# A change to a kernel

A Trainium2 kernel in raw Bass. Each change is traced through the code before it is run; then its result is given, and at the end why.

## The inputs

From the reference program:

~~~python
kernel_name = 'mk_adaln_ffn_d1_seqx_r2_9873a9'
~~~

The reference program's inputs, by name, type and shape:

~~~text
x: float32 [8, 512, 2048]
itok_B_3_7: int32 [8]
L0_cond_A: float32 [8, 2048, 16]
L0_cond_B: float32 [8, 16, 2048]
L0_ffn_weight: float32 [2048, 2048]
L0_ffn_bias: float32 [2048]
L0_ffn_gate_w: float32 [8, 2048]
L0_ffn_in_channel_scale: float32 [8, 2048]
L0_ffn_out_channel_scale: float32 [8, 2048]
~~~

## The kernel

This version passes the check below. Lines that stand in the diff are not repeated here, as marked.

~~~python
from contextlib import ExitStack
import concourse.bass as bass
from concourse import mybir
P = 128
F32 = mybir.dt.float32
F16 = mybir.dt.float16
BF16 = mybir.dt.bfloat16
I32 = mybir.dt.int32
ALU = mybir.AluOpType
ACT = mybir.ActivationFunctionType
AX = mybir.AxisListType
def adaln_ffn(nc, x, ids, lora_a, lora_b, weight, bias, gate_w, ics, ocs, out):
    NB, S, H = x.shape
    NA, O, R = lora_a.shape
    E = gate_w.shape[0]
    C = H // P
    T = S // P
    QW = 512
    Q = O // QW
# ... lines 20 to 25 stand in the diff
    WT = O // P
# ... lines 27 to 32 stand in the diff
    a_v = lora_a.rearrange("a (p c) r -> a p (c r)", c=C)
    w_v = weight.rearrange("(w p) h -> w p h", p=P)
    gate_v = gate_w.rearrange("e (p c) -> p e c", c=C)
    ics_v = ics.rearrange("e (p c) -> p e c", c=C)
    with ExitStack() as ctx:
        def sb(name, shape, dt):
            return ctx.enter_context(nc.sbuf_tensor(name, shape, dt))
        def ps(name, shape, dt):
            return ctx.enter_context(nc.psum_tensor(name, shape, dt))
        def sem(name):
            return ctx.enter_context(nc.semaphore(name))
# ... lines 44 to 57 stand in the diff
        rT = sb("r_T", [K2, 2, T, P], BF16)
        work = sb("work", [P, (OSB + 2) * QW], F32)
        oscale = work[:, 0:OSB * QW].rearrange("p (n q) -> p n q", n=OSB)
        scaled = work[:, OSB * QW:(OSB + 2) * QW].rearrange("p (n q) -> p n q", n=2)
        sgn = work[:, 0:H].bitcast(F16).rearrange("p (n h) -> p n h", n=2)
        bsel = m
        acols = bc[:].rearrange("p c b w -> p (c b w)")[:, 0:C * P].rearrange("p (c n) -> p c n", c=C)
        ident = sb("ident", [P, P], F32)
        ident16 = sb("ident16", [P, P], F16)
        identb = sb("identb", [P, P], BF16)
        rw = sb("b_to_weights", [P, NB, BW], F32)
        ga = sb("gate_a", [P, E], F32)
        diag = sb("batch_diag", [P, NB], F32)
        absmax = sb("absmax", [P, NB + 1], F32)
        allmax = sb("allmax", [P, NB + 1], F32)
        pow2 = sb("pow2", [P, NB + 1], F32)
        upscale = sb("upscale", [P, NB + 1], F32)
        unscale = sb("unscale", [P, NB], F32)
        unow = sb("unscale_now", [P, 2], F32)
        idrow = sb("id_row", [1, NB], I32)
        bxl = sb("bx_logits", [P, T, BW], F32)
        mx = sb("logit_max", [P, T], F32)
        ex = sb("exps", [P, T, E], F32)
        sm = sb("exp_sum", [P, T], F32)
        rs = sb("exp_sum_inv", [P, T], F32)
        rt = sb("routing", [P, T, E], F32)
# ... lines 84 to 98 stand in the diff
               psOs[:].bitcast(F16).rearrange("p (c n) -> p c n", c=HALF)]
        ids_in = sem("ids_in")
        small_in = sem("small_in")
        bias_in = sem("bias_in")
        ocs_in = sem("ocs_in")
        a_in = sem("a_in")
        b_in = sem("b_in")
# ... lines 106 to 117 stand in the diff
        scale_ok = sem("scale_ok")
        ascaled = sem("a_scaled")
        bcmm_done = sem("bcmm_done")
        bc_ok = sem("bc_ok")
        sign_ok = sem("sign_ok")
        wtr_done = sem("wtr_done")
        wt_ok = sem("wt_ok")
        bcur_ok = sem("bcur_ok")
        gfull_ok = sem("gfull_ok")
        ghigh_ok = sem("ghigh_ok")
        glow_ok = sem("glow_ok")
# ... lines 129 to 134 stand in the diff
        exp_in = sem("exp_in")
        exp_ok = sem("exp_ok")
        rp_ok = sem("rp_ok")
        pr_done = sem("pr_done")
        pT_ok = sem("pT_ok")
        rT_ok = sem("rT_ok")
        pre_done = sem("pre_done")
        os_done = sem("os_done")
        oscale_ok = sem("oscale_ok")
        mul_done = sem("mul_done")
# ... lines 145 to 153 stand in the diff
            def at(self, per, c):
                if isinstance(self.j, int):
                    return per * (2 * self.j + self.par) + c
                return self.j * (2 * per) + (per * self.par + c)
            def half(self, per, c):
                return self.j * per + c
        def steps(eng, body):
            with eng.Fori(0, NB // 2 - 1) as j:
                body(Step(j, 0), True, True)
                body(Step(j, 1), True, True)
            body(Step(NB // 2 - 1, 0), True, False)
            body(Step(NB // 2 - 1, 1), False, False)
        @block.sync
        def _(sp):
            def load_x(b, par, q, who):
# ... lines 169 to 186 stand in the diff
            def body(k, ahead, ahead2):
                b = k.at(1, 0)
                src_out = out_v[b] if isinstance(b, int) else out_v[bass.ds(b, 1)].rearrange("b p t h -> (b p) t h")
                def reload(q):
                    b2 = k.at(1, 2)
                    src = x_v[b2] if isinstance(b2, int) else x_v[bass.ds(b2, 1)].rearrange("b p t h -> (b p) t h")
                    sp.wait_ge(stored[k.par][q], k.half(16, 16))
                    load_x(b2, k.par, q, src)
                for q in range(Q):
                    sp.wait_ge(out_ok, k.at(UN, T * (q + 1)))
                    sp.dma_start(src_out[:, :, q * QW:(q + 1) * QW],
                                 xb[:, k.par, :, q * QW:(q + 1) * QW]).then_inc(stored[k.par][q], 16)
                    if ahead2 and q >= 1:
                        reload(q - 1)
                if ahead2:
                    reload(Q - 1)
            steps(sp, body)
            for par in range(2):
                for q in range(Q):
                    sp.wait_ge(stored[par][q], 16 * (NB // 2))
        @block.gpsimd
        def _(pool):
            nc.gpsimd.memset(ident[:], 0.0).then_inc(ident_ok, 1)
            pool.wait_ge(ident_ok, 1)
            nc.gpsimd.affine_select(out=ident[:], in_=ident[:], compare_op=ALU.not_equal, fill=1.0, base=0,
                                    pattern=[[-1, P]], channel_multiplier=1).then_inc(ident_ok, 1)
# ... lines 213 to 223 stand in the diff
            nc.gpsimd.tensor_tensor(asel[:].rearrange("p b c r -> p b (c r)"),
                                    asel[:].rearrange("p b c r -> p b (c r)"),
                                    upscale[:, 0:NB].unsqueeze(2).broadcast_to([P, NB, C * R]),
                                    ALU.mult).then_inc(ascaled, 1)
            pool.wait_ge(ascaled, 2)
            def g_full(b, par, grp, gate_count):
                a = asel[:, b] if isinstance(b, int) else asel[:, bass.ds(b, 1)].rearrange("p b c r -> p (b c) r")
                a = a[:, grp * CQ:(grp + 1) * CQ, :].unsqueeze(3).broadcast_to([P, CQ, R, E])
                for c in range(CQ):
                    cc = grp * CQ + c
                    i = nc.gpsimd.tensor_tensor(gtmp[:, grp % 2, c].rearrange("p (r e) -> p r e", e=E), a[:, c],
                                                icss[:, :, cc].unsqueeze(1).broadcast_to([P, R, E]), ALU.mult)
# ... lines 236 to 246 stand in the diff
                    if 4 * b + grp == 1:
                        pool.wait_ge(bc_ok, C // 2)
                        take_weights(0, 0)
                        take_weights(1, 1)
# ... lines 251 to 257 stand in the diff
                    q, t = divmod(s, T)
                    if s == 0:
                        pool.wait_ge(xtr_done, k.at(UN, UN))
                    xs = xb[:, k.par, t, q * QW:(q + 1) * QW]
                    nc.gpsimd.tensor_tensor(xs, xs, biasb[:, q * QW:(q + 1) * QW], ALU.add).then_inc(xbias_ok, 1)
                    if ahead2 and t == 1:
                        pool.wait_ge(glow_ok, k.at(Q, 2 * Q + q - 1))
                        g_full(k.at(1, 2), k.par, q, None)
            steps(pool, body)
        @block.scalar
        def _(act):
            act.dma_start(idrow[:], ids.rearrange("(a b) -> a b", a=1)).then_inc(ids_in, 16)
            act.dma_start(gate[:], gate_v).then_inc(small_in, 16)
            act.dma_start(icss[:], ics_v).then_inc(small_in, 16)
            act.dma_start(ofull, ocs).then_inc(ocs_in, 16)
            act.wait_ge(ids_in, 16)
            for b in range(NB):
                a = act.value_load(idrow[0:1, b:b + 1], min_val=0, max_val=NA - 1)
                act.dma_start(asel[:, b].rearrange("p c r -> p (c r)"),
# ... lines 277 to 290 stand in the diff
                    act.wait_ge(pre_done, used)
                nc.scalar.activation(m[:, q * QW:(q + 1) * QW], psM[:, q % 2, :], ACT.Copy, scale=unow[:, par:par + 1]).then_inc(m_ok, 1)
            def exps(count):
                act.wait_ge(exp_in, count)
                nc.scalar.activation(ex[:], ex[:], ACT.Exp).then_inc(exp_ok, 1)
            def evac_r(par, count, used):
                act.wait_ge(pr_done, count)
                if used is not None:
                    act.wait_ge(os_done, used)
                nc.scalar.activation(rT[:, par], psR[0:K2], ACT.Copy).then_inc(rT_ok, 1)
            for w in range(WT):
                act.wait_ge(w_in[w % 4], 16 * (w // 4 + 1))
# ... lines 303 to 321 stand in the diff
                for s in range(UN):
                    q, t = divmod(s, T)
                    act.wait_ge(os_done, k.at(UN, s + 1))
                    act.wait_ge(mul_done, k.at(UN, s + 1))
# ... lines 326 to 332 stand in the diff
                            act.wait_ge(m_done, k.at(Q, Q))
                        g_high(k.par, q)
                    if ahead:
                        if s == SOFT:
                            exps(k.at(1, 2))
                        if s == PTR:
                            evac_r(1 - k.par, k.at(1, 2), k.at(UN, 1))
                        if t == 3:
                            evac_m(1 - k.par, q, k.at(Q, Q + q + 1), k.at(UN, s + 1))
            steps(act, body)
# ... lines 343 to 360 stand in the diff
            V.tensor_reduce(diag[:], ident[:].rearrange("p (b r) -> p b r", r=R), AX.X, ALU.add).then_inc(prep, 1)
# ... lines 362 to 379 stand in the diff
                dve.wait_ge(bcmm_done, c // 2 + 1)
                V.tensor_copy(bc[:, c:c + 2].rearrange("p c b w -> p c (b w)"),
                              psM[:, (c // 2) % 2, 0:2 * NB * BW].rearrange("p (c n) -> p c n", c=2)).then_inc(bc_ok, 1)
            def g_low(par, grp, count):
                dve.wait_ge(ghigh_ok, count)
# ... lines 385 to 396 stand in the diff
                                    ALU.subtract).then_inc(exp_in, 1)
                if part == 1:
                    dve.wait_ge(exp_ok, b(1, 1))
                    link(V.tensor_reduce(sm[:], ex[:], AX.X, ALU.add), 3)
                    link(V.reciprocal(rs[:], sm[:]), 4)
                    link(V.tensor_tensor(rt[:], ex[:], rs[:].unsqueeze(2).broadcast_to([P, T, E]), ALU.mult), 5)
                    V.tensor_tensor(pn[:], bxl[:, :, 0:R].unsqueeze(3).broadcast_to([P, T, R, E]),
                                    rt[:].unsqueeze(2).broadcast_to([P, T, R, E]), ALU.mult).then_inc(rp_ok, 1)
                if part == 2:
                    for i in range(PARTS):
                        src = rt if i == 0 else rd
                        for jj in range(PARTS):
                            ins = V.tensor_copy(rparts[:, :, i, jj, :], src[:])
                            if i == PARTS - 1:
                                if jj == PARTS - 1:
                                    ins.then_inc(rp_ok, 1)
                            elif jj == 0:
                                ins.then_inc(chain, 1)
                        if i < PARTS - 1:
                            dve.wait_ge(chain, b(CH, 6 + 2 * i))
                            link(V.tensor_tensor(rd[:], src[:], rparts[:, :, i, 0, :], ALU.subtract), 7 + 2 * i)
            def evac_p(par, count, used):
                dve.wait_ge(pr_done, count)
# ... lines 420 to 432 stand in the diff
            evac_p(0, 1, None)
            def body(k, ahead, ahead2):
                for s in range(UN):
                    q, t = divmod(s, T)
                    n = s % 2
                    dve.wait_ge(pre_done, k.at(UN, s + 1))
                    dve.wait_ge(oscale_ok, k.at(UN, s + 1))
                    V.tensor_tensor(scaled[:, n], psPre[:], oscale[:, s % OSB], ALU.mult).then_inc(mul_done, 1)
                    dve.wait_ge(mul_done, k.at(UN, s + 3))
                    dve.wait_ge(xbias_ok, k.at(UN, s + 1))
                    xs = xb[:, k.par, t, q * QW:(q + 1) * QW]
                    V.tensor_tensor(xs, xs, scaled[:, n], ALU.add).then_inc(out_ok, 1)
                    if ahead2 and t == 3:
# ... lines 446 to 451 stand in the diff
                            evac_p(1 - k.par, k.at(1, 2), k.at(UN, 1))
            for i in range(OSB):
                V.memset(mx[:, i:i + 1], 0.0).then_inc(mul_done, 1)
            steps(dve, body)
        @block.tensor
# ... lines 457 to 481 stand in the diff
                for c in range(t * CQ, (t + 1) * CQ):
                    for part in range(2):
                        i = mm(psM[:, q % 2, :], g[:, par, part, c, :], wt[:, c, q * QW:(q + 1) * QW],
                               start=(c == 0 and part == 0), stop=(c == C - 1 and part == 1))
                if t == T - 1:
                    i.then_inc(m_done, 1)
            def transpose_pr(ready):
                pe.wait_ge(rp_ok, ready)
                for t in range(T):
                    nc.tensor.transpose(psP[:, t, :], pn[:, t].rearrange("p r e -> p (r e)"), ident[:])
# ... lines 492 to 497 stand in the diff
                i = mm(psP[:, 0, 0:E], acols[:, c, :], gate[:, :, c], start=(c == 0), stop=(c == C - 1))
            i.then_inc(ga_done, 1)
            pe.wait_ge(b_in, 16 * NB)
            pe.wait_ge(rw_ok, 2)
            for c in range(C):
                if c >= 4 and c % 2 == 0:
                    pe.wait_ge(bc_ok, c // 2 - 1)
                i = mm(psM[:, (c // 2) % 2, (c % 2) * NB * BW:(c % 2 + 1) * NB * BW], bsel[:, c * P:(c + 1) * P],
# ... lines 506 to 534 stand in the diff
                    q, t = divmod(s, T)
                    sl = slice(q * QW, (q + 1) * QW)
                    if s == 0:
                        pe.wait_ge(pT_ok, k.at(1, 1))
                    if t == 0:
                        pe.wait_ge(m_ok, k.at(Q, q + 1))
                    pe.wait_ge(mul_done, k.at(UN, s + 2))
                    mm(psPre[:], pT[:, k.par, t, :], m[:, sl], start=True, stop=True).then_inc(pre_done, 1)
                    if s == 0:
                        pe.wait_ge(rT_ok, k.at(1, 1))
# ... lines 545 to 560 stand in the diff
            steps(pe, body)
_INS = ['x', 'itok_B_3_7', 'L0_cond_A', 'L0_cond_B', 'L0_ffn_weight', 'L0_ffn_bias', 'L0_ffn_gate_w',
        'L0_ffn_in_channel_scale', 'L0_ffn_out_channel_scale']
def kernel(**inputs):
    import numpy as _np
    import concourse.bacc as _bacc
    from concourse import mybir as _mybir
    from concourse.bass_utils import run_bass_kernel_spmd as _run
    nc = _bacc.Bacc("TRN2", target_bir_lowering=False, num_devices=1, dynamic_dma_scratch_size=1024)
    arrays, args = {}, []
    for name in _INS:
        a = _np.ascontiguousarray(inputs[name])
        arrays[f"in_{name}_dram"] = a
        args.append(nc.dram_tensor(f"in_{name}_dram", a.shape, _mybir.dt.from_np(a.dtype), kind="ExternalInput").ap())
    shape = inputs['x'].shape
    args.append(nc.dram_tensor("out_0_dram", shape, _mybir.dt.float32, kind="ExternalOutput").ap())
    adaln_ffn(nc, *args)
    r = _run(nc, [arrays], core_ids=[0])
    return r.results[0]["out_0_dram"]
~~~

## The check

Each version is built for the chip and then run in the instruction-level simulator with its race detector on. The run must end, and the outputs must be finite and agree with the reference within bounds. A version can fail by a data race, a semaphore race, a deadlock, NaN or inf, wrong values, a read of memory that it has not written, or a refusal by the build. The simulator fills memory that was never written with NaN and refuses most reads of bytes that still belong to an earlier tile. The race detector takes semaphore waits and drains, with what follows from them, as order. Queue order serves between TensorE's matmuls and transposes, except in the row-tile case below; on another engine it does not order a compute instruction's write after an earlier compute instruction's read, whatever the distance. It also counts as data races, when nothing orders them, two engines on one PSUM bank and 32-partition quadrant, reads included; two matmuls from different row tiles of one tiling mode into one bank and quadrant; and two Pool instructions in which different Q7 cores both read or both write the same 16 partitions, the cores being counted from each operand's start partition. A wait on an engine's compute instruction covers its earlier compute instructions. Most reads of SBUF or PSUM bytes last written under another tensor's name are refused, padding included.

## Change 1, to the kernel above

~~~diff
--- before.py
+++ after.py
@@ -20,6 +20,7 @@
     CQ = C // Q
     RE = R * E
     BW = R + E
+    CT = 32
     PARTS = 3
     K2 = PARTS * PARTS * E
     UN = Q * T
@@ -27,6 +28,7 @@
     HALF = C // 2
     OSB = 2
     XTB = 4
+    assert CQ * CT == P and BW <= CT and XTB == CQ
     assert RE == P and NB * R == P and H == O and Q * CQ == C and CQ == T == 4 and NB == 8
     x_v = x.rearrange("b (t p) h -> b p t h", p=P)
     out_v = out.rearrange("b (t p) h -> b p t h", p=P)
@@ -44,14 +46,14 @@
         wt = sb("sign_w_T", [P, C, O], F16)
         xb = sb("x_rows", [P, 2, T, H], F32)
         bc = sb("bx_logit_weights", [P, C, NB, BW], F32)
-        bcur = sb("bx_logit_weights_now", [P, 2, C, BW], F32)
+        bcur = sb("bx_logit_weights_now", [P, 2, C, CT], F32)
         asel = sb("a_selected", [P, NB, C, R], F32)
         icss = sb("in_scale_scaled", [P, E, C], F32)
         gate = sb("gate_cols", [P, E, C], F32)
         g = sb("g_parts", [P, 2, 2, C, RE], F16)
         gtmp = sb("g_full", [P, 2, CQ, RE], F32)
         m = sb("m_rows", [P, O], F32)
-        xT = sb("x_T", [P, XTB, CQ, P], F32)
+        xT = sb("x_T", [P, XTB, T, P], F32)
         biasb = sb("bias_rows", [P, O], F32)
         oparts = sb("out_scale_stack", [K2, O], BF16)
         pT = sb("p_T", [P, 2, T, P], F32)
@@ -84,15 +86,19 @@
         rd = sb("routing_rest", [P, T, E], F32)
         rparts = sb("routing_parts", [P, T, PARTS, PARTS, E], BF16)
         pn = sb("p_rows", [P, T, R, E], F32)
-        op16 = g[0:E].rearrange("p a b c n -> p (a b c n)")[:, 0:PARTS * O].bitcast(BF16).rearrange(
-            "p (i o) -> p i o", i=PARTS)
-        ofull = xT[0:E, :, :, :].rearrange("p n c q -> p (n c q)")
+        ofull = biasb[0:E, :]
+        op16 = [g[0:E, 1, 0].rearrange("p c n -> p (c n)").bitcast(BF16),
+                g[0:E, 1, 1].rearrange("p c n -> p (c n)").bitcast(BF16),
+                pT[0:E].rearrange("p a t n -> p (a t n)").bitcast(BF16)]
+        accs = pn[:].rearrange("p t r e -> p (t r e)")
+        fold = sb("tile_fold", [P, BW], F32)
         psM = ps("ps_m", [P, 2, QW], F32)
         psT = ps("ps_x_T", [P, 2, QW], F32)
         psPre = ps("ps_pre", [P, QW], F32)
         psOs = ps("ps_oscale", [P, QW], F32)
         psP = ps("ps_p_T", [P, T, P], F32)
         psS = ps("ps_small", [P, QW], F32)
+        psA = psP[:].rearrange("p t n -> p (t n)")
         acc = psS[:, 0:T * BW].rearrange("p (t w) -> p t w", t=T)
         psR = psS[:, QW // 2:QW].bitcast(BF16).rearrange("p (t n) -> p t n", t=T)
         psW = [psPre[:].bitcast(F16).rearrange("p (c n) -> p c n", c=HALF),
@@ -106,12 +112,15 @@
         w_in = [sem(f"w_in{i}") for i in range(4)]
         x_in = [[sem(f"x_in{i}_{q}") for q in range(Q)] for i in range(2)]
         stored = [[sem(f"stored{i}_{q}") for q in range(Q)] for i in range(2)]
+        osplit = sem("osplit")
         ostack_in = sem("ostack_in")
         ident_ok = sem("ident_ok")
         opart_ok = sem("opart_ok")
         max_ok = sem("max_ok")
         allmax_ok = sem("allmax_ok")
         acols_ok = sem("acols_ok")
+        bcur_zero = sem("bcur_zero")
+        fold_ok = sem("fold_ok")
         ga_done = sem("ga_done")
         prep = sem("prep")
         rw_ok = sem("rw_ok")
@@ -129,6 +138,8 @@
         xtr_done = sem("xtr_done")
         xT_ok = sem("xT_ok")
         bx_done = sem("bx_done")
+        acc_ok = sem("acc_ok")
+        fold_done = sem("fold_done")
         m_done = sem("m_done")
         m_ok = sem("m_ok")
         chain = sem("chain")
@@ -145,9 +156,10 @@
         xbias_ok = sem("xbias_ok")
         out_ok = sem("out_ok")
         block = ctx.enter_context(nc.Block())
-        UNITS = [[2 * s, 2 * s + 1] if s < 6 else [s + 6] if s < 10 else [] for s in range(UN)]
-        SOFT = 10
-        PTR = 13
+        UNITS = [[2 * s, 2 * s + 1] if 2 * s < C else [] for s in range(UN)]
+        FOLD = C // 2
+        SOFT = FOLD + 1
+        PTR = SOFT + 3
         class Step:
             def __init__(self, j, par):
                 self.j, self.par = j, par
@@ -169,18 +181,20 @@
                 return sp.dma_start(xb[:, par, :, q * QW:(q + 1) * QW],
                                     who[:, :, q * QW:(q + 1) * QW]).then_inc(x_in[par][q], 16)
             for w in range(WT):
+                if w == 2:
+                    sp.wait_ge(a_in, 16)
                 if w >= 4:
                     sp.wait_ge(sign_ok, w - 3)
                 sp.dma_start(xb[:, 1, w % 4, :], w_v[w]).then_inc(w_in[w % 4], 16)
-                if w % 4 == 3:
+                if w % 4 == 0:
                     load_x(0, 0, w // 4, x_v[0])
-                if w == 3:
+                if w == 8:
                     sp.wait_ge(opart_ok, 3)
                     for i in range(PARTS):
                         for jj in range(PARTS):
                             row = (i * PARTS + jj) * E
-                            src = op16[:, jj, :]
-                            sp.dma_start(oparts[row:row + E, :], src).then_inc(ostack_in, 16)
+                            sp.dma_start(oparts[row:row + E, :], op16[jj]).then_inc(ostack_in, 16)
+                    sp.dma_start(biasb[:], bias.rearrange("(a o) -> a o", a=1).broadcast_to([P, O])).then_inc(bias_in, 16)
             sp.wait_ge(sign_ok, WT)
             for q in range(Q):
                 load_x(1, 1, q, x_v[1])
@@ -213,11 +227,18 @@
             pool.wait_ge(ident_ok, 2)
             nc.gpsimd.tensor_copy(ident16[:], ident[:]).then_inc(ident_ok, 1)
             nc.gpsimd.tensor_copy(identb[:], ident[:]).then_inc(ident_ok, 1)
-            pool.wait_ge(a_in, 16 * NB)
-            nc.gpsimd.tensor_copy(acols.rearrange("p c (b r) -> p b c r", b=NB), asel[:]).then_inc(acols_ok, 1)
+            nc.gpsimd.memset(bcur[:], 0.0).then_inc(bcur_zero, 1)
+            for jj in range(CQ):
+                sl = slice(jj * CT, jj * CT + BW)
+                if jj == 0:
+                    nc.gpsimd.tensor_copy(fold[:], ident[:, sl]).then_inc(fold_ok, 1)
+                else:
+                    pool.wait_ge(fold_ok, jj)
+                    nc.gpsimd.tensor_tensor(fold[:], fold[:], ident[:, sl], ALU.add).then_inc(fold_ok, 1)
             pool.wait_ge(max_ok, 2)
             nc.gpsimd.partition_all_reduce(allmax[:], absmax[:], P, bass.bass_isa.ReduceOp.max).then_inc(allmax_ok, 1)
             pool.wait_ge(scale_ok, 1)
+            pool.wait_ge(acols_ok, 1)
             pool.wait_ge(ga_done, 1)
             nc.gpsimd.tensor_tensor(icss[:], icss[:], upscale[:, NB:NB + 1].unsqueeze(2).broadcast_to([P, E, C]),
                                     ALU.mult).then_inc(ascaled, 1)
@@ -236,11 +257,13 @@
                 i.then_inc(gfull_ok, 1)
             def take_weights(b, par):
                 src = bc[:, :, b, :] if isinstance(b, int) else bc[:, :, bass.ds(b, 1), :].rearrange("p c b w -> p c (b w)")
-                nc.gpsimd.tensor_copy(bcur[:, par], src).then_inc(bcur_ok, 1)
+                nc.gpsimd.tensor_copy(bcur[:, par, :, 0:BW], src).then_inc(bcur_ok, 1)
                 u = unscale[:, b:b + 1] if isinstance(b, int) else unscale[:, bass.ds(b, 1)]
                 nc.gpsimd.tensor_copy(unow[:, par:par + 1], u).then_inc(bcur_ok, 1)
             for b in range(2):
                 for grp in range(Q):
+                    if b == 1 and grp == 0:
+                        pool.wait_ge(ostack_in, 16 * K2 // E)
                     if 4 * b + grp >= 2:
                         pool.wait_ge(glow_ok, 4 * b + grp - 1)
                     g_full(b, b % 2, grp, None)
@@ -251,7 +274,7 @@
             pool.wait_ge(bias_in, 16)
             def body(k, ahead, ahead2):
                 if ahead2:
-                    pool.wait_ge(bx_done, k.at(UN, UN))
+                    pool.wait_ge(bx_done, k.at(Q, Q))
                     pool.wait_ge(m_ok, k.at(Q, Q))
                     take_weights(k.at(1, 2), k.par)
                 for s in range(UN):
@@ -277,14 +300,13 @@
                               a_v[bass.ds(a, 1)].rearrange("a p n -> (a p) n")).then_inc(a_in, 16)
                 act.dma_start(bsel[b * R:(b + 1) * R, :],
                               lora_b[bass.ds(a, 1)].rearrange("a r i -> (a r) i")).then_inc(b_in, 16)
-            act.dma_start(biasb[:], bias.rearrange("(a o) -> a o", a=1).broadcast_to([P, O])).then_inc(bias_in, 16)
             def g_high(par, grp):
                 nc.scalar.activation(g[:, par, 0, grp * CQ:(grp + 1) * CQ, :], gtmp[:, grp % 2], ACT.Copy).then_inc(ghigh_ok, 1)
             def evac_x(u, count, tr, free):
                 act.wait_ge(xtr_done, tr)
                 if free is not None:
                     act.wait_ge(bx_done, free)
-                nc.scalar.activation(xT[:, u % XTB], psT[:, u % 2, :].rearrange("p (c n) -> p c n", c=CQ), ACT.Copy).then_inc(xT_ok, 1)
+                nc.scalar.activation(xT[:, u % XTB], psT[:, u % 2, :].rearrange("p (t n) -> p t n", t=T), ACT.Copy).then_inc(xT_ok, 1)
             def evac_m(par, q, count, used):
                 act.wait_ge(m_done, count)
                 if used is not None:
@@ -303,19 +325,19 @@
                 if w >= 2:
                     act.wait_ge(wtr_done, 2 * (w - 1))
                 nc.scalar.activation(sgn[:, w % 2, :], xb[:, 1, w % 4, :], ACT.Sign).then_inc(sign_ok, 1)
-                if w < 8:
-                    if w == 0:
-                        act.wait_ge(ostack_in, 16 * K2 // E)
-                    act.wait_ge(gfull_ok, w + 1)
-                    g_high(w // 4, w % 4)
-                q, t = divmod(w, 4)
-                if t == 3:
-                    for tt in range(T):
-                        u = q * T + tt
-                        evac_x(u, None, u + 1, u - XTB + 1 if u >= XTB else None)
-                    if q == 0:
+                if 3 <= w < 7 or w >= 8 and w < 12:
+                    n = w - 3 if w < 7 else w - 4
+                    act.wait_ge(gfull_ok, n + 1)
+                    g_high(n // 4, n % 4)
+                evac_x(w, None, w + 1, w // CQ if w >= XTB else None)
+                if w >= 8 and w % 4 == 0:
+                    if w == 8:
                         act.wait_ge(bcmm_done, C // 2)
+                        act.wait_ge(bcur_ok, 4)
+                    q = w // 4 - 2
                     evac_m(0, q, q + 1, None)
+            for q in range(Q - 2, Q):
+                evac_m(0, q, q + 1, None)
             exps(1)
             evac_r(0, 1, None)
             def body(k, ahead, ahead2):
@@ -326,7 +348,7 @@
                     nc.scalar.activation(oscale[:, s % OSB, :], psOs[:], ACT.Copy).then_inc(oscale_ok, 1)
                     if ahead:
                         for u in UNITS[s]:
-                            evac_x(u, None, k.at(UN, UN + u + 1), k.at(UN, UN + u - XTB + 1))
+                            evac_x(u, None, k.at(C, C + u + 1), k.at(Q, Q + u // CQ))
                     if ahead2 and t == 2:
                         act.wait_ge(gfull_ok, k.at(Q, 2 * Q + q + 1))
                         if q == 0:
@@ -343,18 +365,24 @@
         @block.vector
         def _(dve):
             V = nc.vector
-            dve.wait_ge(ocs_in, 16)
-            V.tensor_copy(op16[:, 0, :], ofull).then_inc(opart_ok, 1)
-            dve.wait_ge(opart_ok, 1)
-            V.tensor_tensor(ofull, ofull, op16[:, 0, :], ALU.subtract).then_inc(prep, 1)
-            dve.wait_ge(prep, 1)
-            V.tensor_copy(op16[:, 1, :], ofull).then_inc(opart_ok, 1)
-            dve.wait_ge(opart_ok, 2)
-            V.tensor_tensor(op16[:, 2, :], ofull, op16[:, 1, :], ALU.subtract).then_inc(opart_ok, 1)
+            def split_oscale():
+                dve.wait_ge(ocs_in, 16)
+                V.tensor_copy(op16[0], ofull).then_inc(opart_ok, 1)
+                dve.wait_ge(opart_ok, 1)
+                V.tensor_tensor(ofull, ofull, op16[0], ALU.subtract).then_inc(osplit, 1)
+                dve.wait_ge(osplit, 1)
+                V.tensor_copy(op16[1], ofull).then_inc(opart_ok, 1)
+                dve.wait_ge(opart_ok, 2)
+                V.tensor_tensor(op16[2], ofull, op16[1], ALU.subtract).then_inc(opart_ok, 1)
+            def evac_w(w):
+                for half in range(2):
+                    dve.wait_ge(wtr_done, 2 * w + half + 1)
+                    V.tensor_copy(wt[:, half * HALF:(half + 1) * HALF, w * P:(w + 1) * P], psW[half]).then_inc(wt_ok, 1)
             dve.wait_ge(small_in, 32)
             V.tensor_reduce(absmax[:, NB:NB + 1], icss[:].rearrange("p e c -> p (e c)"), AX.X, ALU.max,
                             apply_absolute_value=True).then_inc(max_ok, 1)
             dve.wait_ge(a_in, 16 * NB)
+            V.tensor_copy(acols.rearrange("p c (b r) -> p b c r", b=NB), asel[:]).then_inc(acols_ok, 1)
             V.tensor_reduce(absmax[:, 0:NB], asel[:].rearrange("p b c r -> p b (c r)"), AX.X, ALU.max,
                             apply_absolute_value=True).then_inc(max_ok, 1)
             dve.wait_ge(ident_ok, 4)
@@ -362,18 +390,20 @@
             V.tensor_copy(rw[:, :, 0:R], ident[:].rearrange("p (b r) -> p b r", r=R)).then_inc(rw_ok, 1)
             dve.wait_ge(allmax_ok, 1)
             V.tensor_scalar(allmax[:], allmax[:], 2.0 ** -100, None, ALU.max).then_inc(prep, 1)
-            dve.wait_ge(prep, 3)
+            dve.wait_ge(prep, 2)
             V.tensor_scalar(pow2[:].bitcast(I32), allmax[:].bitcast(I32), 0x7F800000, None,
                             ALU.bitwise_and).then_inc(prep, 1)
-            dve.wait_ge(prep, 4)
+            dve.wait_ge(prep, 3)
             V.reciprocal(upscale[:], pow2[:]).then_inc(prep, 1)
             V.tensor_scalar(unscale[:], pow2[:, 0:NB], pow2[:, NB:NB + 1], 2.0 ** -13, ALU.mult, ALU.mult).then_inc(prep, 1)
-            dve.wait_ge(prep, 5)
+            dve.wait_ge(prep, 4)
             V.tensor_scalar(upscale[:, 0:NB], upscale[:, 0:NB], 2.0 ** 7, None, ALU.mult).then_inc(prep, 1)
             V.tensor_scalar(upscale[:, NB:NB + 1], upscale[:, NB:NB + 1], 2.0 ** 6, None, ALU.mult).then_inc(scale_ok, 1)
+            evac_w(0)
+            evac_w(1)
             dve.wait_ge(ga_done, 1)
             V.tensor_copy(ga[:], psP[:, 0, 0:E]).then_inc(prep, 1)
-            dve.wait_ge(prep, 8)
+            dve.wait_ge(prep, 7)
             V.tensor_tensor(rw[:, :, R:BW], ga[:].unsqueeze(1).broadcast_to([P, NB, E]),
                             diag[:].unsqueeze(2).broadcast_to([P, NB, E]), ALU.mult).then_inc(rw_ok, 1)
             for c in range(0, C, 2):
@@ -385,12 +415,17 @@
                 sl = slice(grp * CQ, (grp + 1) * CQ)
                 V.tensor_tensor(g[:, par, 1, sl, :], gtmp[:, grp % 2], g[:, par, 0, sl, :], ALU.subtract).then_inc(glow_ok, 1)
             CH = 9
+            def evac_acc(b, first):
+                dve.wait_ge(bx_done, b(Q, Q))
+                if not first:
+                    dve.wait_ge(pr_done, b(1, 0))
+                V.tensor_copy(accs, psA).then_inc(acc_ok, 1)
             def softmax(b, part):
                 def link(i, c):
                     i.then_inc(chain, 1)
                     dve.wait_ge(chain, b(CH, c))
                 if part == 0:
-                    dve.wait_ge(bx_done, b(UN, UN))
+                    dve.wait_ge(fold_done, b(1, 1))
                     link(V.tensor_copy(bxl[:], acc), 1)
                     link(V.tensor_reduce(mx[:], bxl[:, :, R:BW], AX.X, ALU.max), 2)
                     V.tensor_tensor(ex[:], bxl[:, :, R:BW], mx[:].unsqueeze(2).broadcast_to([P, T, E]),
@@ -420,13 +455,15 @@
                 if used is not None:
                     dve.wait_ge(pre_done, used)
                 V.tensor_copy(pT[:, par], psP[:]).then_inc(pT_ok, 1)
-            for w in range(WT):
-                if w < 8:
-                    g_low(w // 4, w % 4, w + 1)
-                for half in range(2):
-                    dve.wait_ge(wtr_done, 2 * w + half + 1)
-                    V.tensor_copy(wt[:, half * HALF:(half + 1) * HALF, w * P:(w + 1) * P], psW[half]).then_inc(wt_ok, 1)
+            for w in range(2, WT):
+                evac_w(w)
+                if w == 5:
+                    split_oscale()
+                if 3 <= w < 7 or w >= 8 and w < 12:
+                    n = w - 3 if w < 7 else w - 4
+                    g_low(n // 4, n % 4, n + 1)
             fixed = lambda per, c: c
+            evac_acc(fixed, True)
             softmax(fixed, 0)
             softmax(fixed, 1)
             softmax(fixed, 2)
@@ -446,6 +483,8 @@
                         g_low(k.par, q, k.at(Q, 2 * Q + q + 1))
                     if ahead:
                         nxt = lambda per, c: k.at(per, per + c)
+                        if s == FOLD:
+                            evac_acc(nxt, False)
                         if SOFT <= s < SOFT + 3:
                             softmax(nxt, s - SOFT)
                         if s == PTR:
@@ -457,25 +496,27 @@
         def _(pe):
             mm = nc.tensor.matmul
             def transpose_x(u, par, loaded, free):
-                q, t = divmod(u, T)
                 if loaded is not None:
-                    pe.wait_ge(x_in[par][q], loaded)
+                    pe.wait_ge(x_in[par][u // CQ], loaded)
                 if free is not None:
                     pe.wait_ge(xT_ok, free)
-                for c in range(CQ):
-                    i = nc.tensor.transpose(psT[:, u % 2, c * P:(c + 1) * P],
-                                            xb[:, par, t, q * QW + c * P:q * QW + (c + 1) * P], ident[:])
+                for t in range(T):
+                    i = nc.tensor.transpose(psT[:, u % 2, t * P:(t + 1) * P], xb[:, par, t, u * P:(u + 1) * P],
+                                            ident[:])
                 i.then_inc(xtr_done, 1)
-            def product_x(u, par, ready, free):
-                q, t = divmod(u, T)
+            def product_x(grp, par, ready):
+                pe.wait_ge(xT_ok, ready)
+                for jj in range(CQ):
+                    i = mm(psA[jj * CT:(jj + 1) * CT, :], bcur[:, par, grp * CQ + jj, :],
+                           xT[:, jj].rearrange("p t n -> p (t n)"), start=(grp == 0), stop=(grp == Q - 1))
+                i.then_inc(bx_done, 1)
+            def fold_tiles(ready, free):
                 if free is not None:
                     pe.wait_ge(rT_ok, free)
-                pe.wait_ge(xT_ok, ready)
-                for c in range(CQ):
-                    cc = q * CQ + c
-                    i = mm(acc[:, t, :], xT[:, u % XTB, c, :], bcur[:, par, cc, :],
-                           start=(u == 0 and c == 0), stop=(cc == C - 1), skip_group_check=True)
-                i.then_inc(bx_done, 1)
+                pe.wait_ge(acc_ok, ready)
+                for t in range(T):
+                    i = mm(acc[:, t, :], accs[:, t * P:(t + 1) * P], fold[:], start=True, stop=True)
+                i.then_inc(fold_done, 1)
             def product_m(q, t, par, free):
                 if t == 0 and free is not None:
                     pe.wait_ge(m_ok, free)
@@ -492,6 +533,18 @@
                 for t in range(T):
                     i = nc.tensor.transpose(psR[0:K2, t, :], rparts[:, t].rearrange("p i j e -> p (i j e)"), identb[:])
                 i.then_inc(pr_done, 1)
+            def transpose_w(w):
+                pe.wait_ge(sign_ok, w + 1)
+                for half in range(2):
+                    if w >= 1:
+                        pe.wait_ge(wt_ok, 2 * (w - 1) + half + 1)
+                    for c in range(HALF):
+                        i = nc.tensor.transpose(psW[half][:, c, :],
+                                                sgn[:, w % 2, half * HALF + c:H:C], ident16[:])
+                    i.then_inc(wtr_done, 1)
+            pe.wait_ge(ident_ok, 4)
+            transpose_w(0)
+            transpose_w(1)
             pe.wait_ge(small_in, 32)
             pe.wait_ge(acols_ok, 1)
             for c in range(C):
@@ -506,29 +559,27 @@
                        rw[:].rearrange("p b w -> p (b w)"), start=(c % 2 == 0), stop=True, skip_group_check=True)
                 if c % 2 == 1:
                     i.then_inc(bcmm_done, 1)
+            transpose_x(0, 0, 16, None)
+            transpose_x(1, 0, None, None)
             pe.wait_ge(bc_ok, C // 2)
-            for w in range(WT):
-                pe.wait_ge(sign_ok, w + 1)
-                for half in range(2):
-                    if w >= 1:
-                        pe.wait_ge(wt_ok, 2 * (w - 1) + half + 1)
-                    for c in range(HALF):
-                        i = nc.tensor.transpose(psW[half][:, c, :],
-                                                sgn[:, w % 2, half * HALF + c:H:C], ident16[:])
-                    i.then_inc(wtr_done, 1)
-                if w % 4 == 3:
-                    q = w // 4
+            for w in range(2, WT + 4):
+                if w < WT:
+                    transpose_w(w)
+                    transpose_x(w, 0, 16 if w % CQ == 0 else None, w - 1)
+                    if w % CQ == CQ - 1:
+                        if w < CQ:
+                            pe.wait_ge(bcur_ok, 2)
+                            pe.wait_ge(fold_ok, CQ)
+                        product_x(w // CQ, 0, w + 1)
+                if w == WT:
+                    fold_tiles(1, None)
+                if w >= 4:
+                    q, t = divmod(w - 4, T)
+                    if t == 0:
+                        pe.wait_ge(wt_ok, 2 * w)
                     if q == 0:
-                        pe.wait_ge(bcur_ok, 2)
-                    for t in range(T):
-                        u = q * T + t
-                        transpose_x(u, 0, 16 if t == 0 else None, u - 1 if u >= 2 else None)
-                        product_x(u, 0, u + 1, None)
-                    pe.wait_ge(wt_ok, 2 * (w + 1))
-                    if q == 0:
-                        pe.wait_ge(glow_ok, Q)
-                    for t in range(T):
-                        product_m(q, t, 0, q - 1 if q >= 2 else None)
+                        pe.wait_ge(glow_ok, t + 1)
+                    product_m(q, t, 0, q - 1 if q >= 2 else None)
             transpose_pr(2)
             def body(k, ahead, ahead2):
                 for s in range(UN):
@@ -545,16 +596,18 @@
                     mm(psOs[:], rT[:, k.par, t, :], oparts[:, sl], start=True, stop=True).then_inc(os_done, 1)
                     if ahead:
                         for u in UNITS[s]:
-                            uq, ut = divmod(u, T)
                             transpose_x(u, 1 - k.par,
-                                        (k.half(16, 16) if k.par == 0 else k.half(16, 32)) if ut == 0 else None,
-                                        k.at(UN, UN + u - 1))
+                                        k.half(16, 16 + 16 * k.par) if u % CQ == 0 else None,
+                                        k.at(C, C + u - 1))
                         if s == 0:
                             pe.wait_ge(glow_ok, k.at(Q, 2 * Q))
                             pe.wait_ge(bcur_ok, k.at(2, 4))
                         product_m(q, t, 1 - k.par, k.at(Q, Q + q - 1))
                         for u in UNITS[s]:
-                            product_x(u, 1 - k.par, k.at(UN, UN + u + 1), k.at(1, 1) if u == 0 else None)
+                            if u % CQ == CQ - 1:
+                                product_x(u // CQ, 1 - k.par, k.at(C, C + u + 1))
+                        if s == FOLD:
+                            fold_tiles(k.at(1, 2), None)
                         if s == PTR:
                             transpose_pr(k.at(2, 4))
             pe.wait_ge(ostack_in, 16 * K2 // E)
~~~

### Trace

1. Hunks in order.
   - Constants: CT=32 is added, with an assert.
   - SBUF: bcur widens to [P,2,16,32]. xT is relabelled, with the same bytes. ofull moves into biasb and op16 into g and pT. accs is a view of pn, fold is new, and psA is a view of psP.
   - Semaphores: osplit, bcur_zero, fold_ok, acc_ok and fold_done are new.
   - UNITS, FOLD=8, SOFT=9 and PTR=12.
   - SP: the x loads move to w%4==0, and the stack and bias DMAs move to w==8.
   - Pool: bcur memset, fold sum, an acols_ok wait, an ostack_in wait, and bx_done in units of Q.
   - ACT: the prologue loop now has one evac_x per w, with the g_high and evac_m calls shifted. The loop evac_x counts change.
   - DVE: split_oscale, evac_w, acols copy, evac_acc, and prep counts down by one.
   - PE: transpose_x per column block, column-tiled product_x, fold_tiles, transpose_w, and a new prologue order.

2. Sizes: C=16, Q=4, T=4, NB=8, R=16, E=8, BW=24, H=O=2048, WT=UN=16, K2=72. SBUF per partition:
   - wt and xb: 131072.
   - bc 12288, bcur 4096, asel 8192, icss and gate 1024: 156672.
   - g 16384, gtmp 4096, m 8192, xT 8192, biasb 8192, oparts 4096, pT 4096: 209920.
   - rT 1024, work 8192, identities 1024, rw 768: 220928.
   - The small statistics, bxl, routing tensors, rparts 576, pn 2048 and fold 96: about 224744.

   224 KiB is 229376, less the 1024 scratch leaves 228352. About 3600 bytes remain, and padding of the dozen tiny tensors takes a few hundred. Space is not the failure.

3. Is product_x legal? Its output `psA[jj * CT:(jj + 1) * CT, :]` is 32 partitions by 512 fp32, one bank. lhsT is [128,32] and rhs [128,512]. The four jj land in four column tiles of one bank. The Trainium skill's PSUM page says that different column tiles may use one bank at once, and that a first matmul's clear covers only the quadrants it writes. So `start=(grp == 0)` of one jj leaves the other three sums alone. Legal.

4. Could op16 in g and pT be overwritten before the nine stack DMAs read it? g par 1 is first written by g_high at n=4, behind gfull_ok 5. Pool issues that g_full after `pool.wait_ge(ostack_in, 16 * K2 // E)`, which is 144 = 9·16. evac_p(0) writes pT on DVE after g_low(n=4), which waits on ghigh_ok 5. Both writes therefore follow the DMAs. The bias DMA over ofull follows `sp.wait_ge(opart_ok, 3)`, the last reader.

5. accs over pn: evac_acc in the loop waits on pr_done k.at(1,1), which is 1 at step 0, the prologue transpose_pr. The later write of pn in softmax part 1 follows part 0's wait on fold_done. psA and psP alternate: product_x at s=1 comes after PE's `pe.wait_ge(pT_ok, k.at(1, 1))` at s==0, and transpose_pr comes after fold_tiles' acc_ok wait. Ordered.

6. Prep counts: the old increment from split_oscale is gone from prep. diag and the clamp give 2, pow2 gives 3, reciprocal and unscale give 5, the upscale multiply 6, and ga 7. The wait for upscale is at 4, at reciprocal. The final wait is 7. The constants agree.

7. Now the start-up order, engine by engine. PE begins:
   `pe.wait_ge(ident_ok, 4)`, `transpose_w(0)`, `transpose_w(1)`, then the gate matmuls, the bc matmul loop, and only after that `transpose_x(0, 0, 16, None)` and `transpose_x(1, 0, None, None)`.
   transpose_w(0) waits on sign_ok 1. transpose_w(1) opens with `pe.wait_ge(sign_ok, w + 1)`, which is sign_ok 2.

8. ACT's prologue at w=0: wait w_in[0] at 16, Sign into sgn slot 0, sign_ok becomes 1. The g_high test fails for w=0. Then comes the unconditional
   `evac_x(w, None, w + 1, w // CQ if w >= XTB else None)`.
   Its parameters are (u, count, tr, free), so tr=1, and its first line is `act.wait_ge(xtr_done, tr)`. ACT stops until xtr_done is 1.

9. Can anything else raise xtr_done? Its only printed increment is at the end of transpose_x, and the first such call on PE stands after transpose_w(1). Can anything else raise sign_ok to 2? Its only increment is the Sign activation in ACT's loop, whose w=1 trip comes after evac_x(0). The two meet:
   - ACT holds at xtr_done ≥ 1 with sign_ok = 1.
   - PE holds at sign_ok ≥ 2 inside transpose_w(1) with xtr_done = 0.

   Could the instruction streams slip past each other? Raw waits run in each engine's program order, and the Trainium skill's overview gives each engine its own instruction stream. PE's pull-ahead concerns only weight loads, not a transpose past a wait. The cycle stands on every schedule.

10. The old order for comparison: ACT called evac_x only when t == 3, after four Signs, and PE's transposes of x came after transpose_w(3), so neither waited on the other early. The new early pair on PE, with the bc work between it and transpose_x(0), is what meets the per-w evac_x.

11. Others stuck behind it: DVE passes evac_w(0) with wtr_done 2, then waits in evac_w(1) for wtr_done 3. rw_ok stops at 1, so bc never forms. SP has issued w=0..3 (a_in 16 comes from ACT's queue before its loop) and x quarter 0; its w=4 trip needs sign_ok 1 and passes, and w=5 waits on sign_ok 2. Pool waits on ga_done. None of them feeds ACT or PE.

12. Is there a race before the stall? The acols copy on DVE writes bc after a_in 128, and PE's read follows acols_ok. The w DMA at w=4 overwrites slot 0 of xb after sign_ok 1. evac_w(0) follows wtr_done. fold and the bcur memset touch fresh bytes; fold's chain waits on each fold_ok. Nothing unordered shows.

13. Forecast: the build rules, space and early ordering show no fault. The ACT–PE cycle at w=0 is certain and precedes any output, so the kernel is expected to hang with ACT on xtr_done and PE on sign_ok.

Verdict before the run: it deadlocks (chance of passing: 3 in 100).

### Result

The version failed with a semaphore race.

~~~text
SemaphoreRace: SP (I-56) waits for semaphore $104 a_in >= 16, which can be met by Activation (I-716) (incremented it to 16) and also by Activation (I-791) (incremented it to 96): on hardware the wait may pass after either.
~~~

## Trying a fix

The message says that SP's I-56 waits for `a_in >= 16`, and that Activation's I-716 (reaching 16) or I-791 (reaching 96) can meet it. The added line `sp.wait_ge(a_in, 16)` at w == 2 brings this about. ACT issues NB = 8 loads of `asel`, each adding 16, with no order between their completions, so the first 16 names no particular load. The wait has to count all eight, 128, as DVE's wait on `a_in` already does. That still holds the later weight loads behind the `asel` loads.

A second fault lies behind it, steps 8 and 9: ACT's `evac_x(0)` wants `xtr_done` 1 before the second Sign, while PE's `transpose_w(1)` wants `sign_ok` 2. ACT must issue Sign 1 before `evac_x(0)`; this keeps PE's new order.

~~~diff
--- before.py
+++ after.py
@@ -183,5 +183,5 @@
             for w in range(WT):
                 if w == 2:
-                    sp.wait_ge(a_in, 16)
+                    sp.wait_ge(a_in, 16 * NB)
                 if w >= 4:
                     sp.wait_ge(sign_ok, w - 3)
@@ -330,5 +330,6 @@
                     act.wait_ge(gfull_ok, n + 1)
                     g_high(n // 4, n % 4)
-                evac_x(w, None, w + 1, w // CQ if w >= XTB else None)
+                for u in ([] if w == 0 else [0, 1] if w == 1 else [w]):
+                    evac_x(u, None, u + 1, u // CQ if u >= XTB else None)
                 if w >= 8 and w % 4 == 0:
                     if w == 8:
~~~

At 128 every `asel` load is counted and no other increment exists; ACT issues them after `ids_in` alone, so SP cannot block. At w = 1 ACT reaches `sign_ok` 2 first, PE then passes the gate and `bc` work, which needs nothing further from ACT, and raises `xtr_done` to 2. From w = 2 the counts agree, with `xT_ok` still in order. The remaining risk is a hidden fault in the column-tiled products or the shared bytes, which have not yet run to the end. Chance of passing: 80 in 100.

The patched version passed the check.

The run confirms that both hunks together pass; neither was tested alone, and the patched version was not run on a chip. The count of 128 cures the race. It also orders the weight loads from w = 2 on behind all eight `asel` loads, which their data does not need, though it keeps the pacing. That the second hunk was needed rests on the code, since no run showed the hang.

## Why change 1 failed

A wait for at least a count of DMA increments is a semaphore race when an increment that it does not count is ordered neither after the wait nor after the increments that it counts. The eight `asel` loads have no such order, so different ones can bring `a_in` to 16. The Trainium skill's DMA page supports it: completion is not FIFO, and DMAs that share a semaphore can fill a count between them. Before the change, the printed waits on `a_in` all asked for `16 * NB`.

On a chip this race alone should be harmless (not run): the DMA behind the wait writes `xb[:, 1, w % 4, :]` from `w_v[w]` and uses nothing that the `a_in` DMAs load.

The trace in hindsight. Step 1 listed the SP hunk without its added `sp.wait_ge(a_in, 16)`, and step 11 touched it only as "a_in 16 comes from ACT's queue before its loop". It was assumed that reaching 16 was the whole question; the printed loop over `NB` was enough to foresee the race. Steps 12 and 13 are therefore false in finding no early ordering fault, and the forecast missed a fault met before the stall. Step 2 also miscounts `rT`: [K2, 2, T, P] in BF16 takes 2·4·128·2 = 2048 bytes per partition, not 1024, so the total is about 225768 and about 2600 bytes remain; its conclusion that space is not the failure stands.

The cycle in steps 7 to 9 stands by the code. No run shows it, since the race was reported first, and the patched version no longer has it: it evacuates nothing at w=0, and at w=1 both Signs are issued before ACT waits on `xtr_done`.

To carry over. When a change adds a wait on a semaphore that several DMAs in flight increment, compare its threshold with the total. A partial count is safe only where the increments left out are ordered after the wait or after those counted; otherwise different DMAs can meet it, and the checker refuses it even where the wait only paces a queue.
